# A change to a kernel

A Trainium2 kernel in raw Bass. Each change is traced through the code before it is run; then its result is given, and at the end why.

## The inputs

From the reference program:

~~~python
kernel_name = 'mk_decoder_postln_d2_seqx_r8_5334b3'
~~~

The reference program's inputs, by name, type and shape:

~~~text
x: float32 [16, 128, 256]
ctx_2048: float32 [16, 128, 256]
L0_attn_W: float32 [512, 256]
L0_attn_b: float32 [512]
L0_xattn_ssm_kernel: float32 [16, 256]
L0_xattn_D: float32 [16]
L0_ffn_select_weight: float32 [8, 256, 8]
L0_ffn_select_mean_diff: float32 [8, 256]
L0_ffn_imp_center: float32 [8]
L0_ffn_imp_slope: float32 [8]
L0_ffn_lora_update: float32 [8, 256, 8]
L0_ffn_lora_degen: float32 [8, 256, 8]
L0_ffn_bias_w: float32 [8, 256]
L0_ffn_debias_w: float32 [8, 256]
L1_attn_Wq: float32 [256, 256]
L1_attn_Wk: float32 [64, 256]
L1_attn_Wv: float32 [64, 256]
L1_attn_Wo: float32 [256, 256]
L1_xattn_ln_w: float32 [256]
L1_xattn_ln_b: float32 [256]
L1_xattn_wq: float32 [2048, 256]
L1_xattn_wq_scale: float32 []
L1_xattn_q_in_scale: float32 [256]
L1_xattn_wqx: float32 [2048, 256]
L1_xattn_wqx_scale: float32 []
L1_xattn_qx_in_scale: float32 [256]
L1_xattn_wk: float32 [1024, 256]
L1_xattn_wk_scale: float32 []
L1_xattn_k_in_scale: float32 [256]
L1_xattn_wv: float32 [1024, 256]
L1_xattn_wv_scale: float32 []
L1_xattn_v_in_scale: float32 [256]
L1_xattn_w_kv_x: float32 [2048, 256]
L1_xattn_qln_w: float32 [128]
L1_xattn_qln_b: float32 [128]
L1_xattn_kln_w: float32 [128]
L1_xattn_kln_b: float32 [128]
L1_xattn_qxln_w: float32 [128]
L1_xattn_qxln_b: float32 [128]
L1_xattn_kxln_w: float32 [128]
L1_xattn_kxln_b: float32 [128]
L1_xattn_wproj: float32 [256, 4096]
L1_xattn_proj_w_scale: float32 []
L1_xattn_proj_in_scale: float32 []
L1_xattn_proj_smooth: float32 [4096]
L1_ffn_w_gate: float32 [256, 8]
L1_ffn_w1: float32 [8, 256, 512]
L1_ffn_w3: float32 [8, 256, 512]
L1_ffn_w2: float32 [8, 512, 256]
~~~

## The kernel

This version passes the check below. Parts that the changes do not touch are left out, as marked.

~~~python
import numpy as np
import concourse.bass as bass
from concourse import mybir
from contextlib import ExitStack
F32, F32R, BF16 = mybir.dt.float32, mybir.dt.float32r, mybir.dt.bfloat16
I32, U16 = mybir.dt.int32, mybir.dt.uint16
ACT = mybir.ActivationFunctionType
ALU = mybir.AluOpType
AX = mybir.AxisListType
B, S, C = 16, 128, 256
P = 128
CB = C // P
TOK = B * S
# ... lines 14 to 17 left out
CH, CD = 16, 8
NE0, NS0 = 8, 8
SEL, UPD = NE0 * NS0, NE0 * NS0
FW = SEL + UPD + NE0
HQ, HKV, HD = 16, 4, 16
G, D = 8, 128
UW = 4 * D
# ... lines 25 to 29 left out
E, I = 8, 512
# ... lines 31 to 46 left out
        self.eng, self.sem, self.base, self.n, self.i, self.per = eng, sem, 0, 0, None, 0
# ... lines 48 to 85 left out
def build(nc, io, stop=99):
    ctx = ExitStack()
    with ctx:
        held = []
        def sem(name):
            held.append(nc.alloc_semaphore(name=name))
            return held[-1]
# ... lines 93 to 97 left out
        def sbuf(c, name, shape, dt):
            return c.enter_context(nc.sbuf_tensor(name, shape, dt))
        X = sbuf(ctx, "X", [P, B, C], F32)
        XT = sbuf(ctx, "XT", [P, CB, TOK], F32)
        small = sbuf(ctx, "small", [P, NSMALL], F32)
        ident = sbuf(ctx, "ident", [P, P], F32)
# ... lines 104 to 145 left out
def norm_layer(tag, nc, io, sem, sbuf, X, XT, small, ident, ps, col, cols, from_channels=False,
# ... lines 147 to 149 left out
    ctx = ExitStack()
    HB = B // 2
    with ctx:
        st = stats if stats is not None else sbuf(ctx, tag + "_st", [P, B, 6], F32)
        total, diff, var, rstd, shift, power = (sbuf(ctx, f"{tag}_m{k}", [P, B], F32) for k in range(6))
        s_tok = sem(tag + "_tok")
        s_var = sem(tag + "_var")
        s_rstd = sem(tag + "_rstd")
# ... lines 158 to 162 left out
        s_cst = sem(tag + "_cst")
# ... lines 164 to 172 left out
        with nc.Block() as block:
# ... lines 174 to 191 left out
            def _(pe):
# ... lines 193 to 211 left out
                if back:
                    for tg in range(NTG):
                        half, odd = tg // 2, tg % 2
# ... lines 215 to 229 left out
            def _(act):
                def evacuate(tg):
                    for k in range(CB):
                        act.wait_ge(s_back, tg * 2 + k + 1)
                        out, bank = XT[:, k, tg * W512:(tg + 1) * W512], ps[tg * 2 + k][:, :]
                        if affine:
                            ins = act.activation(out, bank, ACT.Identity, bias=col(affine[1], k), scale=col(affine[0], k))
                        else:
                            ins = act.activation(out, bank, ACT.Copy)
# ... lines 239 to 259 left out
            def _(dve):
                link = Links(dve, s_link)
                def statistics(half):
                    if through:
                        dve.wait_ge(d_in[half], 16)
                    if stats is None:
                        for b in range(half * HB, half * HB + HB):
                            if from_channels and b % 2 == 0:
                                dve.wait_ge(s_tok, b // 2 + 1)
                            ins = dve.bn_stats(st[:, b, :], tile(b))
# ... lines 270 to 293 left out
    ctx = ExitStack()
# ... lines 295 to 360 left out
def conv_layer(ct, d_c, nc, io, sem, sbuf, X, XT, small, ident, ps, col, cols):
    ctx = ExitStack()
    with ctx:
# ... lines 364 to 366 left out
        kv = sbuf(ctx, "kv", [P, 2, CB, W512], F32)
        prod = sbuf(ctx, "prod", [P, CB, W512], F32)
        d_t = [sem(f"b_dt{k}") for k in range(4)]
        s_rev, s_tz, s_kv, s_mm, s_prod, s_red, s_add = (sem("b_" + n) for n in
                                                        ("rev", "tz", "kv", "mm", "prod", "red", "add"))
        HB = B // 2
# ... lines 373 to 377 left out
        with nc.Block() as block:
# ... lines 379 to 388 left out
            def _(pool):
# ... lines 390 to 394 left out
                def products(u):
                    if u.before(2):
                        pool.wait_ge(s_mm, u.n - 1)
                    half = (u.g % 2) * HB
                    for k in range(CB):
                        c = ct_v[:, k, half:half + HB, bass.ds(head(u) * CD, CD)]
                        ins = pool.tensor_tensor(kv[:, u.g % 2, k, :].rearrange("p (b j i) -> p b j i", j=CD, i=CD),
# ... lines 402 to 419 left out
            def _(dve):
# ... lines 421 to 427 left out
                def queries(u):
                    dve.wait_ge(s_mm, u.n + 1)
                    half = (u.g % 2) * HB
# ... lines 431 to 446 left out
def routed_layer(nc, io, sem, sbuf, X, XT, small, ident, ps, col, cols):
    ctx = ExitStack()
    with ctx:
# ... lines 450 to 453 left out
        cst = sbuf(ctx, "cst", [P, FW], F32)
        ones = sbuf(ctx, "c_ones", [P, P], F32)
        prio = sbuf(ctx, "prio", [P, NE0], F32)
        u_ = sbuf(ctx, "u_", [P, B, SEL + UPD], F32)
# ... lines 458 to 460 left out
        sc = sbuf(ctx, "sc", [P, B, NE0], F32)
# ... lines 462 to 471 left out
        s_one, s_pr, s_cm, s_cst, s_mm, s_u, s_z, s_ex, s_mk, s_t, s_te, s_o, s_x, s_link = (
# ... lines 473 to 475 left out
        with nc.Block() as block:
# ... lines 477 to 488 left out
            def _(pool):
                pool.memset(ones[:, :], 1.0)
                for n in range(NE0):
                    ins = pool.memset(prio[:, n:n + 1], float(NE0 - n))
# ... lines 493 to 526 left out
            def _(act):
                for b in range(B):
                    ins = act.activation(sq[:, b, :], X[:, b, :], ACT.Square, accum_out=xx[:, b:b + 1])
# ... lines 530 to 537 left out
            def _(dve):
# ... lines 539 to 552 left out
                for q in range(B // 2):
# ... lines 554 to 557 left out
                    ins = dve.tensor_copy(xm[:, 2 * q:2 * q + 2, :], bank[:, :, SEL + UPD:FW])
# ... lines 559 to 584 left out
                for h in range(2):
                    bs = slice(h * 8, h * 8 + 8)
                    ins = dve.tensor_tensor(mk[:, bs, 0:UPD].rearrange("p b (n s) -> p b n s", s=NS0),
# ... lines 588 to 596 left out
def causal_layer(row_stats, quant, nc, io, sem, sbuf, X, XT, small, ident, ps, col, cols):
    ctx = ExitStack()
    with ctx:
        QB = HQ // HKV
# ... lines 601 to 608 left out
        qt = sbuf(ctx, "qt_", [P, 2, QB * P], F32)
        kd = sbuf(ctx, "kd", [P, 2, HKV, P], F32)
        v = sbuf(ctx, "d_v", [P, 2, HKV, HD + 1], F32)
        neg = sbuf(ctx, "neg", [P, 2, HKV], F32)
        sb_ = sbuf(ctx, "sb_", [P, 2, HKV, P], F32)
        pt = sbuf(ctx, "pt_", [P, 2, HKV, P], F32)
        rec = sbuf(ctx, "rec", [P, QB, HKV], F32)
# ... lines 616 to 620 left out
        (s_cst, s_xs, s_mm, s_q, s_k, s_s, s_mx, s_sub, s_ex, s_tp, s_cp, s_c, s_rc, s_cn, s_ct, s_cc, s_o, s_x) = (
            sem("d_" + n) for n in ("cst", "xs", "mm", "q", "k", "s", "mx", "sub", "ex", "tp", "cp", "c", "rc", "cn",
                                    "ct", "cc", "o", "x"))
        bQ, bK, bS, bT, bC, bF = ps[0], ps[1], ps[2:4], ps[4:6], ps[6], ps[7]
        PEEL = 2
        PER = 2 * QB
        def batch(u):
            return u.b * 2 + u.g // QB
        with nc.Block() as block:
# ... lines 630 to 653 left out
            def _(pe):
# ... lines 655 to 676 left out
                def scores(u):
# ... lines 678 to 722 left out
            def _(act):
# ... lines 724 to 730 left out
                def queries(u):
# ... lines 732 to 737 left out
                    act.activation(qt[:, par, :], bQ[:, :], ACT.Copy).then_inc(s_q, 1)
                def exps(u):
                    act.wait_ge(s_sub, u.n + 1)
                    act.activation(sb_[:, u.g % 2, :, :], sb_[:, u.g % 2, :, :], ACT.Exp,
                                   scale=float(HD) ** -0.5).then_inc(s_ex, 1)
                def turned(u):
                    act.wait_ge(s_tp, u.n + 1)
                    if u.before(2):
                        act.wait_ge(s_c, u.n - 1)
                    act.activation(pt[:, u.g % 2, :, :], bT[u.g % 2][:, :].rearrange("p (h k) -> p h k", h=HKV),
                                   ACT.Copy).then_inc(s_cp, 1)
                def context(u):
# ... lines 750 to 752 left out
                    act.wait_ge(s_o, batch(u) + 1)
                    act.activation(cxt[:, :, :], bF[:, 0:C].rearrange("p (k s) -> p k s", k=CB),
                                   ACT.Copy).then_inc(s_cc, 1)
# ... lines 756 to 766 left out
            def _(dve):
                dve.sem_inc(s_x, 1)
                quant.constants(dve, col, cols).then_inc(s_const, 1)
                dve.wait_ge(s_const, 1)
                dve.wait_ge(s_cst, 4)
# ... lines 772 to 783 left out
                def maxima(u):
                    dve.wait_ge(s_s, u.n + 1)
                    bank = bS[u.g % 2][:, :].rearrange("p (h k) -> p h k", h=HKV)
                    dve.tensor_reduce(neg[:, u.g % 2, :], bank, AX.X, ALU.max).then_inc(s_mx, 1)
                    dve.wait_ge(s_mx, u.n + 1)
                    if u.before(2):
                        dve.wait_ge(s_tp, u.n - 1)
                    dve.tensor_tensor(sb_[:, u.g % 2, :, :], bank,
                                      neg[:, u.g % 2, :].unsqueeze(2).to_broadcast([P, HKV, P]),
                                      ALU.subtract).then_inc(s_sub, 1)
                def normal(u):
# ... lines 795 to 799 left out
                    dve.reciprocal(rec[:, :, :], c[:, :, :, HD]).then_inc(s_rc, 1)
# ... lines 801 to 806 left out
                def residual(u):
# ... lines 808 to 810 left out
                    dve.wait_ge(s_o, b + 2)
                    x = X[:, bass.ds(b, 1), :].rearrange("p a c -> p (a c)")
                    dve.tensor_tensor(x, x, bF[:, C:2 * C], ALU.add).then_inc(s_x, 1)
                def statistics(u):
                    if u.g % QB == QB - 1:
                        b = batch(u)
                        dve.wait_ge(s_x, b + 2)
# ... lines 818 to 825 left out
                dve.wait_ge(s_x, B + 1)
class Weights:
# ... lines 828 to 855 left out
    def scale(self, act, w, i):
# ... lines 857 to 862 left out
        for a, z, j in parts:
            ins = act.activation(raw[:, a:z], raw[:, a:z], ACT.Copy, scale=self.quant.fold[:, j, k:k + 1])
        if parts:
            ins.then_inc(self.s_scl, 1)
        else:
            act.sem_inc(self.s_scl, 1)
    def sums(self, dve, w, i):
# ... lines 870 to 874 left out
        dve.tensor_reduce(mean, self.raw(w, i)[:, 0:heads * D].rearrange("p (h d) -> p h d", d=D), AX.X, ALU.add
                          ).then_inc(self.s_sum, 1)
        dve.wait_ge(self.s_sum, self.count(w, i))
        dve.tensor_scalar(mean, mean, -1.0 / D, None, ALU.mult).then_inc(self.s_avg, 1)
    def centre(self, dve, w, i):
        heads = self.heads(w, i)
        dve.wait_ge(self.s_avg, self.count(w, i))
        hd = self.raw(w, i)[:, 0:heads * D].rearrange("p (h d) -> p h d", d=D)
        dve.tensor_tensor(hd, hd, self.mean[:, 0:heads].unsqueeze(2).to_broadcast([P, heads, D]), ALU.add
                          ).then_inc(self.s_ctr, 1)
    def high(self, act, w, i):
        act.wait_ge(self.s_ctr, self.count(w, i))
        act.activation(self.quant.whi[:, w % 2, i // CB, i % CB, :], self.raw(w, i), ACT.Copy).then_inc(self.s_hi, 1)
    def low(self, pool, w, i):
        pool.wait_ge(self.s_hi, self.count(w, i))
        pool.tensor_tensor(self.quant.wlo[:, w % 2, i // CB, i % CB, :], self.raw(w, i),
                           self.quant.whi[:, w % 2, i // CB, i % CB, :].bitcast(F32), ALU.subtract).then_inc(self.s_lo, 1)
    def rows_high(self, act, w, i):
        act.wait_ge(self.d_p, 16 * (w - self.first) + 16)
        act.activation(self.quant.phi[:, w % 2, i, :, :], self.raw_rows(w, i), ACT.Copy).then_inc(self.s_phi, 1)
    def rows_low(self, pool, w, i):
        pool.wait_ge(self.s_phi, self.count(w, i, 2))
        pool.tensor_tensor(self.quant.plo[:, w % 2, i, :, :], self.raw_rows(w, i),
                           self.quant.phi[:, w % 2, i, :, :].bitcast(F32), ALU.subtract).then_inc(self.s_plo, 1)
class Quant:
    def __init__(self, ctx, sbuf):
        self.whi = sbuf(ctx, "whi", [P, 2, 2, CB, UW], F32R)
        self.wlo = sbuf(ctx, "wlo", [P, 2, 2, CB, UW], F32R)
# ... lines 903 to 909 left out
    def constants(self, dve, col, cols):
# ... lines 911 to 915 left out
        for h, names in enumerate((("qw", "qb", "kw", "kb"), ("qxw", "qxb", "kxw", "kxb"))):
            for j, name in enumerate(names):
                k = (float(D) ** -0.5 if j < 2 else 1.0) * (1.0 if j % 2 else float(D) ** 0.5)
                ins = dve.tensor_scalar(self.aff[:, h, j:j + 1], col(name), k, None, ALU.mult)
        return ins
# ... lines 921 to 923 left out
    ctx = ExitStack()
# ... lines 925 to 932 left out
def round_codes(ctx, xq, quant, nc, io, sem, sbuf, X, XT, small, ident, ps, col, cols):
# ... lines 934 to 938 left out
    p2 = sbuf(ctx, "p20", [P, 2, TOK], BF16)
# ... lines 940 to 942 left out
    s_y, s_clamp, s_power, s_magic, s_signs, s_z, s_acted, s_copied = (
        sem("e_" + n) for n in ("y", "clamp", "power", "magic", "signs", "z", "acted", "copied"))
# ... lines 945 to 948 left out
    with nc.Block() as block:
# ... lines 950 to 958 left out
        def _(pe):
            pe.wait_ge(s_signs, 4)
            for n in range(N):
                for q in range(TILES):
# ... lines 963 to 970 left out
                    pe.matmul(bank(n, q), minus[:, :], m[:, n % 2, at], start=False, stop=True).then_inc(s_z, 1)
        @block.scalar
        def _(act):
            def scaled(n):
                if n >= 3:
                    act.wait_ge(s_z, (n - 2) * TILES)
                act.activation(y[:, n % 3, :], XT[:, n % CB, :], ACT.Copy,
                               scale=quant.inv[:, n // CB, n % CB:n % CB + 1]).then_inc(s_y, 1)
            scaled(0)
            scaled(1)
            for n in range(N):
                if n + 2 < N:
                    scaled(n + 2)
                for q in range(BY_ACT):
                    act.wait_ge(s_z, n * TILES + q + 1)
                    act.activation(code(n, q), bank(n, q), ACT.Copy).then_inc(s_acted, 1)
            act.wait_ge(s_acted, N * BY_ACT)
        @block.vector
        def _(dve):
            halves = [slice(h * HALF, (h + 1) * HALF) for h in range(2)]
            def round_up(n):
                dve.wait_ge(s_y, n + 1)
                for h in halves:
                    dve.tensor_scalar(y[:, n % 3, h], y[:, n % 3, h], FP8_MAX, -FP8_MAX, ALU.min, ALU.max).then_inc(s_clamp, 1)
                for i, h in enumerate(halves):
                    dve.wait_ge(s_clamp, 2 * n + i + 1)
                    dve.tensor_scalar(p2[:, n % 2, h].bitcast(U16), y[:, n % 3, h].bitcast(U16), 0x7F80, None,
                                      ALU.bitwise_and).then_inc(s_power, 1)
                if n >= 2:
                    dve.wait_ge(s_z, (n - 1) * TILES)
                for i, h in enumerate(halves):
                    dve.wait_ge(s_power, 2 * n + i + 1)
                    dve.tensor_scalar(m[:, n % 2, h], p2[:, n % 2, h], FP8_MIN_NORMAL, ROUND, ALU.max, ALU.mult
                                      ).then_inc(s_magic, 1)
            def copied(n):
                for q in range(BY_ACT, TILES):
                    dve.wait_ge(s_z, n * TILES + q + 1)
# ... lines 1008 to 1014 left out
class Pair:
    def __init__(self, n):
        self.n, self.w, self.b = n, n // B, n % B
        self.cross, self.p = divmod(self.w, PAIRS)
        self.slot, self.par, self.place = self.w % 2, n % 2, n % 4
def in_steps(stages):
    units = 2 * PAIRS * B
    for step in range(units + max(lag for _, lag in stages)):
        for stage, lag in stages:
            if 0 <= step - lag < units:
                stage(Pair(step - lag))
def attention(xq, row_stats, quant, nc, io, sem, sbuf, X, XT, small, ident, ps, col, cols):
    ctx = ExitStack()
    QW = 2 * D
    HEADS = 4
    UNITS = 2 * PAIRS * B
    SELF = PAIRS * B
    KEYS, VALUES, CROSS = 1, 2, 3
    CHI, CLO = 0, 1
    invsm, aff, pscale = quant.invsm, quant.aff, quant.pscale
    whi, wlo, phi, plo = quant.whi, quant.wlo, quant.phi, quant.plo
    with ctx:
        weights = Weights("aw_", quant, 1, io, sem, sbuf, ctx)
        raw = sbuf(ctx, "raw_context", [P, 2, CB, S], F32)
        stat = sbuf(ctx, "stat", [P, 2, 18], F32)
# ... lines 1040 to 1050 stand in the diff
        tot = sbuf(ctx, "tot", [P, 2, HEADS], F32)
        rec = sbuf(ctx, "rec_", [P, 2, HEADS], F32)
        y = sbuf(ctx, "y", [P, 2, HEADS * S], BF16)
        m = sbuf(ctx, "m", [P, 2, HEADS * S], BF16)
# ... lines 1055 to 1064 stand in the diff
        def context(u, after):
            b = u.n - (SELF - B) - after
            return b if 0 <= b < B else None
        def piece(u, first, every, count):
            i, off = divmod(u.b - first, every)
            return i if u.w + 1 < 2 * PAIRS and off == 0 and 0 <= i < count else None
        with nc.Block() as block:
            @block.sync
            def _(sp):
                def load_weights(u):
                    if piece(u, 1, 1, 1) is not None:
                        weights.load(sp, u.w + 1)
                        weights.load_rows(sp, u.w + 1)
                def load_context(u):
                    b = context(u, 1)
                    if b is None:
                        return
                    if b >= 2:
                        sp.wait_ge(s_clo, b - 1)
                    sp.dma_start(raw[:, b % 2, :, :], io["ctxT"].rearrange("(k p) n -> p k n", p=P)[
                        :, :, b * S:(b + 1) * S]).then_inc(d_c[b % 2], 16)
# ... lines 1086 to 1092 stand in the diff
                    if u.w and u.b == 0:
                        pe.wait_ge(weights.s_lo, weights.count(u.w, CB - 1))
                    x = columns(CROSS if u.cross else 0, u.b)
                    for k in range(CB):
                        pe.matmul(bQ[:, :], x[:, k, :], whi[:, u.slot, 0, k, :], start=(k == 0), stop=False)
                        mm = pe.matmul(bQ[:, :], x[:, k, :], wlo[:, u.slot, 0, k, :], start=False, stop=(k == CB - 1))
                    mm.then_inc(s_q, 1)
# ... lines 1100 to 1105 stand in the diff
                        if u.p == 0:
                            pe.wait_ge(s_clo, u.b + 1)
                        hi, lo = columns(CHI, u.b), columns(CLO, u.b)
                        for k in range(CB):
                            pe.matmul(bKV[:, :], hi[:, k, :], whi[:, u.slot, 1, k, :], start=(k == 0), stop=False)
                            pe.matmul(bKV[:, :], hi[:, k, :], wlo[:, u.slot, 1, k, :], start=False, stop=False)
                            mm = pe.matmul(bKV[:, :], lo[:, k, :], whi[:, u.slot, 1, k, :], start=False, stop=(k == CB - 1))
                    else:
                        for a, e, j in ((0, QW, KEYS), (QW, UW, VALUES)):
                            x = columns(j, u.b)
                            for k in range(CB):
                                pe.matmul(bKV[:, a:e], x[:, k, :], whi[:, u.slot, 1, k, a:e], start=(k == 0), stop=False)
                                mm = pe.matmul(bKV[:, a:e], x[:, k, :], wlo[:, u.slot, 1, k, a:e], start=False,
                                               stop=(k == CB - 1))
                    mm.then_inc(s_kv, 1)
                def turn_q(u):
                    pe.wait_ge(s_qn, u.n + 1)
                    if u.n >= 1:
                        pe.wait_ge(s_qt, u.n)
                    for h in range(HEADS):
                        mm = pe.transpose(bTQ[:, h * S:(h + 1) * S], qn[:, u.par, h, :], ident[:, :])
                    mm.then_inc(s_tq, 1)
                def turn_k(u):
                    pe.wait_ge(s_kvn, u.n + 1)
# ... lines 1130 to 1136 stand in the diff
                    pe.wait_ge(s_kt, u.n + 1)
                    if u.n >= 1:
                        pe.wait_ge(s_ex, u.n)
                    for h in range(HEADS):
                        mm = pe.matmul(bS[:, h * S:(h + 1) * S], qkt[:, u.par, h, :], qkt[:, u.par, HEADS + h // 2, :],
                                       start=True, stop=True)
                    mm.then_inc(s_sc, 1)
# ... lines 1144 to 1160 stand in the diff
                    if u.n >= 1:
                        pe.wait_ge(s_x, u.n)
                    if u.w and u.b == 0:
                        pe.wait_ge(weights.s_plo, weights.count(u.w, 1, 2))
                    for h in range(HEADS):
                        for part in (phi, plo):
# ... lines 1167 to 1174 stand in the diff
                    b = context(u, 3)
                    if b is None:
                        return
                    act.wait_ge(d_c[b % 2], 16 * (b // 2) + 16)
                    act.wait_ge(s_kv, SELF - B + b + 1)
                    act.activation(columns(CHI, b), raw[:, b % 2, :, :], ACT.Copy).then_inc(s_chi, 1)
                def prepare(u):
                    i = piece(u, 3, 1, PIECES)
                    if i is not None:
                        weights.scale(act, u.w + 1, i)
                    i = piece(u, 7, 2, PIECES)
                    if i is not None:
                        if u.w:
                            act.wait_ge(s_kv, u.w * B)
                        weights.high(act, u.w + 1, i)
                    i = piece(u, 10, 2, 2)
                    if i is not None:
                        if u.w:
                            act.wait_ge(s_w, u.w * B)
                        weights.rows_high(act, u.w + 1, i)
                def turned_q(u):
                    act.wait_ge(s_tq, u.n + 1)
                    if u.n >= 2:
                        act.wait_ge(s_sc, u.n - 1)
                    a = aff[:, u.cross, :]
                    act.activation(qkt[:, u.par, 0:HEADS, :], bTQ[:, :].rearrange("p (h s) -> p h s", h=HEADS),
                                   ACT.Identity, bias=a[:, 1:2], scale=a[:, 0:1]).then_inc(s_qt, 1)
                def turned_k(u):
                    act.wait_ge(s_tk, u.n + 1)
                    if u.n >= 2:
                        act.wait_ge(s_sc, u.n - 1)
# ... lines 1206 to 1211 stand in the diff
                        act.wait_ge(s_tp, u.n - 1)
                    for h in range(HEADS):
                        ins = act.activation(pr[:, u.par, h, :], bS[:, h * S:(h + 1) * S], ACT.Exp,
                                             bias=neg[:, u.par, h:h + 1], accum_out=tot[:, u.par, h:h + 1])
                    ins.then_inc(s_ex, 1)
                def turned_p(u):
# ... lines 1218 to 1224 stand in the diff
                        act.wait_ge(s_t, u.n - 1)
                    for h in range(HEADS):
                        head = HEADS * u.w + h
# ... lines 1228 to 1240 stand in the diff
                        return
                    pool.wait_ge(s_chi, b + 1)
                    pool.tensor_tensor(columns(CLO, b), raw[:, b % 2, :, :], columns(CHI, b).bitcast(F32),
                                       ALU.subtract).then_inc(s_clo, 1)
                def prepare(u):
                    i = piece(u, 7, 2, PIECES)
                    if i is not None:
                        if u.w:
                            pool.wait_ge(s_kv, u.w * B)
                        weights.low(pool, u.w + 1, i)
                    i = piece(u, 10, 2, 2)
                    if i is not None:
                        if u.w:
                            pool.wait_ge(s_w, u.w * B)
# ... lines 1255 to 1267 stand in the diff
                                       rec[:, u.par, :].unsqueeze(2).to_broadcast([P, HEADS, S]), ALU.mult).then_inc(s_pn, 1)
                def rounded(u):
                    pool.wait_ge(s_t, u.n + 1)
# ... lines 1271 to 1303 stand in the diff
                        dve.wait_ge(s_ex, u.n - 1)
                    dve.tensor_reduce(neg[:, u.par, :], bS[:, :].rearrange("p (h s) -> p h s", h=HEADS),
                                      AX.X, ALU.max, negate=True).then_inc(s_neg, 1)
                def reciprocals(u):
                    dve.wait_ge(s_ex, u.n + 1)
                    if u.n >= 2:
                        dve.wait_ge(s_pn, u.n - 1)
                    dve.reciprocal(rec[:, u.par, :], tot[:, u.par, :]).then_inc(s_rec, 1)
                def clamp(u):
                    dve.wait_ge(s_y, u.n + 1)
                    dve.tensor_scalar(y[:, u.par, :], y[:, u.par, :], FP8_MAX, -FP8_MAX, ALU.min, ALU.max).then_inc(s_yc, 1)
                def power(u):
                    dve.wait_ge(s_yc, u.n + 1)
                    if u.n >= 2:
                        dve.wait_ge(s_z, u.n - 1)
                    dve.tensor_scalar(m[:, u.par, :].bitcast(U16), y[:, u.par, :].bitcast(U16), 0x7F80, None,
                                      ALU.bitwise_and).then_inc(s_p2, 1)
                def magic(u):
                    dve.wait_ge(s_p2, u.n + 1)
                    dve.tensor_scalar(m[:, u.par, :], m[:, u.par, :], FP8_MIN_NORMAL, ROUND, ALU.max, ALU.mult).then_inc(s_m, 1)
                def rounding(u):
                    dve.wait_ge(s_m, u.n + 1)
                    dve.tensor_tensor(t[:, u.par, :], y[:, u.par, :], m[:, u.par, :], ALU.add).then_inc(s_t, 1)
                def residual(u):
                    dve.wait_ge(s_w, u.n + 1)
                    dve.scalar_tensor_tensor(X[:, u.b, :], bW[:, 0:C], pscale[:, 0:1], X[:, u.b, :], ALU.mult, ALU.add
                                             ).then_inc(s_x, 1)
                    if u.w == 2 * PAIRS - 1:
                        dve.wait_ge(s_x, u.n + 1)
                        dve.bn_stats(row_stats[:, u.b, :], X[:, u.b, :])
                def prepare(u):
                    i = piece(u, 5, 2, PIECES)
                    if i is not None:
                        weights.sums(dve, u.w + 1, i)
# ... lines 1338 to 1345 stand in the diff
        self.gate = sbuf(ctx, "moe_gate", [P, CB, E], F32)
        self.low = sbuf(ctx, "w_low", [P, 2, E, 2 * I], F32R)
        self.high = sbuf(ctx, "w_high", [P, 2, E, 2 * I], F32R)
        self.w2 = sbuf(ctx, "w2", [P, E, 2 * I], F32)
        self.up_loaded = nc.alloc_semaphore(name="experts_up_loaded")
        self.w2_loaded = nc.alloc_semaphore(name="experts_w2_loaded")
    def load_up(self, sp, io, experts):
        for e in experts:
            for i, name in enumerate(("w1", "w3")):
# ... lines 1355 to 1362 left out
def moe_layer(experts, nc, io, sem, sbuf, X, XT, small, ident, ps, col, cols):
    ctx = ExitStack()
# ... lines 1365 to 1369 left out
    with ctx:
        spare = XT[:, :, :].rearrange("p k n -> p (k n)")
        HB = B // 2
        taken = HB * ROW
        xrow = [spare[:, 0:taken].rearrange("p (b c) -> p b c", b=HB),
                sbuf(ctx, "f_xrow", [P, HB, ROW], F32)[:, :, :]]
        buf = []
        for n, inner in ((B, E),) * 7 + ((E, B), (1, E * B), (1, P), (1, P), (NT + 1, E)):
            buf.append(spare[:, taken:taken + n * inner].rearrange("p (b e) -> p b e", e=inner))
            taken += n * inner
        lg, ex, p_, one, two, mask, pos, count, all_ones, tri, ones, past = buf
        all_ones, tri, ones = all_ones[:, 0, :], tri[:, 0, :], ones[:, 0, :]
        h, ht = (spare[:, i * 2 * I:(i + 1) * 2 * I].rearrange("p (b c) -> p b c", b=2) for i in range(2))
# ... lines 1383 to 1404 left out
        (s_hi, s_lo, s_xh, s_cst, s_row, s_xrow, s_th, s_d, s_ex, s_mask, s_cnt, s_rows, s_own, s_xt, s_xe, s_up, s_si, s_mu, s_ht,
         s_he, s_y, s_wr, s_wt, s_ye, s_go, s_link) = (sem("f_" + n) for n in (
             "hi", "lo", "xh", "cst", "row", "xrow", "th", "d", "ex", "mask", "cnt", "rows", "own", "xt", "xe", "up", "si", "mu",
             "ht", "he", "y", "wr", "wt", "ye", "go", "link"))
        bX, bU, bH, bY = ps[0], (ps[1:3], ps[3:5]), ps[5], ps[6:8]
        PER, PEEL = 3, 2
        TURN_X, UP, DOWN, ADD = 2, 3, 4, 5
        def slot(u):
            return u.b_par * PER + u.g
        with nc.Block() as block:
# ... lines 1415 to 1428 left out
            def _(pe):
                pe.wait_ge(s_cst, 4)
# ... lines 1431 to 1444 left out
                def turn_x(u):
# ... lines 1446 to 1448 left out
                    for k in range(CB):
                        mm = pe.transpose(bX[:, k * P:(k + 1) * P], xin[:, slot(u), k * P:(k + 1) * P], ident[:, :])
# ... lines 1451 to 1465 left out
                def turn_h(u):
# ... lines 1467 to 1469 left out
                    for j in range(IB):
                        mm = pe.transpose(bH[:, j * P:(j + 1) * P], h[:, slot(u) % 2, j * P:(j + 1) * P], ident[:, :])
                    mm.then_inc(s_ht, 1)
                def down(u):
                    place = (u.g + DOWN) % PER
                    if u.peeled and u.n == NT - 1 and place == 0:
                        place = PER
# ... lines 1477 to 1479 left out
                    for j in range(IB):
                        mm = pe.matmul(bY[slot(u) % 2][:, 0:C], ht[:, slot(u) % 2, j * P:(j + 1) * P],
                                       w2[:, bass.ds(expert[place], 1), j * C:(j + 1) * C], start=(j == 0), stop=(j == IB - 1))
                    mm.then_inc(s_y, 1)
                skewed(pe, NT // PER, PER, [(load_experts, UP), (turn_h, DOWN), (turn_x, TURN_X), (up, UP), (down, DOWN)], PEEL)
            @block.scalar
            def _(act):
# ... lines 1487 to 1489 left out
                act.activation(ex[:, :, :], p_[:, :, :], ACT.Exp, scale=SOFTCAP).then_inc(s_ex, 1)
                for b in range(B):
                    act.activation(xrow[b // HB][:, b % HB, 0:C], X[:, b, :], ACT.Copy).then_inc(s_xrow, 1)
                act.wait_ge(d_init, 16)
                act.wait_ge(experts.up_loaded, 16 * 2 * E)
                for e in range(0, E, PIECE):
                    for i in range(2):
                        act.activation(high[:, i, e:e + PIECE, :], low[:, i, e:e + PIECE, :].bitcast(F32), ACT.Copy
                                       ).then_inc(s_hi, 1)
                def turned_x(u):
# ... lines 1500 to 1502 left out
                    act.activation(xhi[:, slot(u) % 2, :], bX[:, 0:C], ACT.Copy).then_inc(s_xh, 1)
# ... lines 1504 to 1508 left out
                def turned_h(u):
                    act.wait_ge(s_ht, u.n + 1)
                    if u.before(2):
                        act.wait_ge(s_y, u.n - 1)
                    act.activation(ht[:, slot(u) % 2, :], bH[:, :], ACT.Copy).then_inc(s_he, 1)
                skewed(act, NT // PER, PER, [(turned_h, DOWN), (turned_x, TURN_X), (silu, UP)], PEEL)
            @block.gpsimd
            def _(pool):
# ... lines 1517 to 1519 left out
                for half, rows_ in enumerate(xrow):
                    pool.iota(rows_[:, :, ROW_ID].bitcast(I32), pattern=[[P, HB]], base=half * HB * P, channel_multiplier=1
                              ).then_inc(s_row, 1)
                for n in range(E):
                    ins = pool.memset(prio[:, n:n + 1], float(E - n))
                ins.then_inc(s_cst, 1)
                pool.memset(ones[:, :], 1.0).then_inc(s_cst, 1)
                pool.memset(tri[:, :], 1.0).then_inc(s_cst, 1)
                pool.wait_ge(s_cst, 3)
                pool.affine_select(out=tri[:, :], in_=tri[:, :], compare_op=ALU.is_ge, fill=0.0,
                                   base=-1, pattern=[[1, P]], channel_multiplier=-1).then_inc(s_cst, 1)
# ... lines 1531 to 1551 left out
            def _(dve):
# ... lines 1553 to 1558 left out
                dve.wait_ge(s_cst, 1)
                dve.wait_ge(s_row, 2)
                link(dve.tensor_reduce(mx[:, :], lg[:, :, :], AX.X, ALU.max))
                dve.tensor_tensor(p_[:, :, :], lg[:, :, :], over(mx[:, :]), ALU.subtract).then_inc(s_d, 1)
                dve.wait_ge(s_ex, 1)
# ... lines 1564 to 1575 left out
                dve.tensor_tensor(mask[:, :, :], one[:, :, :], two[:, :, :], ALU.add).then_inc(s_mask, 1)
# ... lines 1577 to 1607 left out
                for e in range(0, E, PIECE):
                    for i in range(2):
                        dve.wait_ge(s_hi, e // PIECE * 2 + i + 1)
                        dve.tensor_tensor(low[:, i, e:e + PIECE, :], low[:, i, e:e + PIECE, :].bitcast(F32),
                                          high[:, i, e:e + PIECE, :].bitcast(F32), ALU.subtract).then_inc(s_lo, 1)
# ... lines 1613 to 1631 left out
                def result(u):
                    dve.wait_ge(s_wt, u.n + 1)
                    dve.wait_ge(s_y, u.n + 1)
# ... lines 1635 to 1639 left out
def _launch_arrays(i):
# ... lines 1641 to 1654 left out
    ctx = a["ctx_2048"].reshape(TOK, C)
# ... lines 1656 to 1664 left out
    QB, PAD = HQ // HKV, P // HKV
# ... lines 1666 to 1674 left out
    kv = a[n + "w_kv_x"].reshape(2, G * D, C)
# ... lines 1676 to 1695 left out
~~~

## The check

Each version is built for the chip and then run in the instruction-level simulator with its race detector on. The run must end, and the outputs must be finite and agree with the reference within bounds. A version can fail by a data race, a semaphore race, a deadlock, NaN or inf, wrong values, a read of memory that it has not written, or a refusal by the build. The simulator fills memory that was never written with NaN and refuses most reads of bytes that still belong to an earlier tile.

## Change 1, to the kernel above

~~~diff
--- before.py
+++ after.py
@@ -1040,11 +1040,14 @@
         var = sbuf(ctx, "var", [P, 2, 6], F32)
         half = sbuf(ctx, "half", [P, 6], F32)
         deps = sbuf(ctx, "deps", [P, 6], F32)
-        rstd = sbuf(ctx, "rstd", [P, 2, 8], F32)
+        rstd = sbuf(ctx, "rstd", [P, 2, 6], F32)
         spare = XT[:, :, :].rearrange("p k n -> p (k n)")
         qn = spare[:, 0:2 * UW].rearrange("p (i h d) -> p i h d", i=2, h=HEADS)
-        kvn = spare[:, 2 * UW:6 * UW].rearrange("p (i h d) -> p i h d", i=4, h=HEADS)
-        pt = spare[:, 6 * UW:8 * UW].rearrange("p (i n) -> p i n", i=2)
+        kn = spare[:, 2 * UW:3 * UW].rearrange("p (i h d) -> p i h d", i=2, h=2)
+        vhi = sbuf(ctx, "vhi", [P, 4, 2, D], F32R)
+        vlo = sbuf(ctx, "vlo", [P, 4, 2, D], F32R)
+        pthi = sbuf(ctx, "pthi", [P, 2, HEADS * S], F32R)
+        ptlo = sbuf(ctx, "ptlo", [P, 2, HEADS * S], F32R)
         qkt = sbuf(ctx, "qkt", [P, 2, HEADS + 2, S], F32)
         neg = sbuf(ctx, "neg_", [P, 2, HEADS], F32)
         pr = sbuf(ctx, "pr_", [P, 2, HEADS, S], F32)
@@ -1055,10 +1058,10 @@
         t = sbuf(ctx, "t", [P, 2, HEADS * S], F32)
         z = sbuf(ctx, "z", [P, 2, HEADS * S], F32R)
         d_c = [sem(f"u_dc{k}") for k in range(2)]
-        names = ("cst", "chi", "clo", "q", "kv", "stat", "var", "rstd", "qn", "kvn", "tq", "tk", "qt", "kt", "sc", "neg",
-                 "ex", "rec", "pn", "tp", "pt", "o", "y", "yc", "p2", "m", "t", "z", "w", "x")
-        (s_cst, s_chi, s_clo, s_q, s_kv, s_stat, s_var, s_rstd, s_qn, s_kvn, s_tq, s_tk, s_qt, s_kt, s_sc, s_neg,
-         s_ex, s_rec, s_pn, s_tp, s_pt, s_o, s_y, s_yc, s_p2, s_m, s_t, s_z, s_w, s_x) = (sem(f"u_{n}") for n in names)
+        names = ("cst", "chi", "clo", "q", "kv", "stat", "kstat", "var", "rstd", "qn", "kvn", "tq", "tk", "qt", "kt", "sc", "neg",
+                 "ex", "rec", "pn", "tp", "pt", "ptl", "vh", "vl", "o", "y", "yc", "p2", "m", "t", "z", "w", "x")
+        (s_cst, s_chi, s_clo, s_q, s_kv, s_stat, s_kstat, s_var, s_rstd, s_qn, s_kvn, s_tq, s_tk, s_qt, s_kt, s_sc, s_neg,
+         s_ex, s_rec, s_pn, s_tp, s_pt, s_ptl, s_vh, s_vl, s_o, s_y, s_yc, s_p2, s_m, s_t, s_z, s_w, s_x) = (sem(f"u_{n}") for n in names)
         bQ, bKV, bTQ, bTK, bS, bR, bO, bW = ps
         def columns(j, b):
             return xq[:, j, :, b * S:(b + 1) * S]
@@ -1086,7 +1089,7 @@
                 in_steps([(load_weights, 0), (load_context, 0)])
             @block.tensor
             def _(pe):
-                pe.wait_ge(s_cst, 3)
+                pe.wait_ge(s_cst, 2)
                 def queries(u):
                     if u.n >= 1:
                         pe.wait_ge(s_qn, u.n)
@@ -1100,6 +1103,7 @@
                 def keys_values(u):
                     if u.n >= 1:
                         pe.wait_ge(s_kvn, u.n)
+                        pe.wait_ge(s_vl, u.n)
                     if u.w and u.b == 0:
                         pe.wait_ge(weights.s_lo, weights.count(u.w, PIECES - 1))
                     if u.cross:
@@ -1130,7 +1134,7 @@
                     if u.n >= 1:
                         pe.wait_ge(s_kt, u.n)
                     for h in range(2):
-                        mm = pe.transpose(bTK[:, h * S:(h + 1) * S], kvn[:, u.place, h, :], ident[:, :])
+                        mm = pe.transpose(bTK[:, h * S:(h + 1) * S], kn[:, u.par, h, :], ident[:, :])
                     mm.then_inc(s_tk, 1)
                 def scores(u):
                     pe.wait_ge(s_qt, u.n + 1)
@@ -1144,17 +1148,20 @@
                 def turn_p(u):
                     pe.wait_ge(s_pn, u.n + 1)
                     if u.n >= 1:
-                        pe.wait_ge(s_pt, u.n)
+                        pe.wait_ge(s_ptl, u.n)
                     for h in range(HEADS):
                         mm = pe.transpose(bR[:, h * S:(h + 1) * S], pr[:, u.par, h, :], ident[:, :])
                     mm.then_inc(s_tp, 1)
                 def values(u):
-                    pe.wait_ge(s_pt, u.n + 1)
+                    pe.wait_ge(s_ptl, u.n + 1)
+                    pe.wait_ge(s_vl, u.n + 1)
                     if u.n >= 1:
                         pe.wait_ge(s_y, u.n)
                     for w in range(2):
                         two = slice(w * 2 * S, (w + 1) * 2 * S)
-                        mm = pe.matmul(bO[:, two], kvn[:, u.place, 2 + w, :], pt[:, u.par, two], start=True, stop=True)
+                        pe.matmul(bO[:, two], vhi[:, u.place, w, :], pthi[:, u.par, two], start=True, stop=False)
+                        pe.matmul(bO[:, two], vhi[:, u.place, w, :], ptlo[:, u.par, two], start=False, stop=False)
+                        mm = pe.matmul(bO[:, two], vlo[:, u.place, w, :], pthi[:, u.par, two], start=False, stop=True)
                     mm.then_inc(s_o, 1)
                 def output(u):
                     pe.wait_ge(s_z, u.n + 1)
@@ -1167,8 +1174,8 @@
                             mm = pe.matmul(bW[:, 0:C], z[:, u.par, h * S:(h + 1) * S], part[:, u.slot, h // 2, h % 2, :],
                                            start=(h == 0 and part is phi), stop=(h == HEADS - 1 and part is plo))
                     mm.then_inc(s_w, 1)
-                in_steps([(queries, 0), (keys_values, 0), (turn_p, 3), (turn_q, 1), (output, 5), (turn_k, 1), (values, 3),
-                          (scores, 1)])
+                in_steps([(output, 6), (values, 4), (scores, 2), (keys_values, 0), (queries, 0), (turn_p, 3), (turn_k, 1),
+                          (turn_q, 1)])
             @block.scalar
             def _(act):
                 def context_high(u):
@@ -1206,6 +1213,12 @@
                     a = aff[:, u.cross, :]
                     act.activation(qkt[:, u.par, HEADS:HEADS + 2, :], bTK[:, 0:2 * S].rearrange("p (h s) -> p h s", h=2),
                                    ACT.Identity, bias=a[:, 3:4], scale=a[:, 2:3]).then_inc(s_kt, 1)
+                def values_high(u):
+                    act.wait_ge(s_kstat, u.n + 1)
+                    if u.n >= 4:
+                        act.wait_ge(s_o, u.n - 3)
+                    act.activation(vhi[:, u.place, :, :], bKV[:, QW:UW].rearrange("p (h d) -> p h d", h=2), ACT.Copy
+                                   ).then_inc(s_vh, 1)
                 def exps(u):
                     act.wait_ge(s_neg, u.n + 1)
                     if u.n >= 2:
@@ -1218,7 +1231,7 @@
                     act.wait_ge(s_tp, u.n + 1)
                     if u.n >= 2:
                         act.wait_ge(s_o, u.n - 1)
-                    act.activation(pt[:, u.par, :], bR[:, :], ACT.Copy).then_inc(s_pt, 1)
+                    act.activation(pthi[:, u.par, :], bR[:, :], ACT.Copy).then_inc(s_pt, 1)
                 def scaled(u):
                     act.wait_ge(s_o, u.n + 1)
                     if u.n >= 2:
@@ -1228,13 +1241,13 @@
                         ins = act.activation(y[:, u.par, h * S:(h + 1) * S], bO[:, h * S:(h + 1) * S], ACT.Copy,
                                              scale=invsm[:, head:head + 1])
                     ins.then_inc(s_y, 1)
-                in_steps([(turned_q, 2), (turned_k, 2), (prepare, 0), (context_high, 0), (scaled, 4), (exps, 2), (turned_p, 3)])
+                in_steps([(turned_k, 1), (values_high, 0), (turned_q, 1), (scaled, 3), (prepare, 0), (context_high, 0),
+                          (exps, 1), (turned_p, 2)])
             @block.gpsimd
             def _(pool):
                 pool.memset(half[:, :], -0.5).then_inc(s_cst, 1)
-                pool.memset(rstd[:, :, :], 1.0).then_inc(s_cst, 1)
                 pool.memset(deps[:, :], D * LN_EPS).then_inc(s_cst, 1)
-                pool.wait_ge(s_cst, 3)
+                pool.wait_ge(s_cst, 2)
                 def context_low(u):
                     b = context(u, 4)
                     if b is None:
@@ -1255,13 +1268,14 @@
                         weights.rows_low(pool, u.w + 1, i)
                 def deviation(u):
                     pool.wait_ge(s_stat, u.n + 1)
+                    pool.wait_ge(s_kstat, u.n + 1)
                     v = var[:, u.par, :]
                     pool.tensor_tensor(v, stat[:, u.par, 2:18:3], deps[:, :], ALU.add).then_inc(s_var, 1)
                     pool.wait_ge(s_var, u.n + 1)
                     if u.n >= 2:
                         pool.wait_ge(s_qn, u.n - 1)
                         pool.wait_ge(s_kvn, u.n - 1)
-                    pool.tensor_tensor(rstd[:, u.par, 0:6], v, half[:, :], ALU.pow).then_inc(s_rstd, 1)
+                    pool.tensor_tensor(rstd[:, u.par, :], v, half[:, :], ALU.pow).then_inc(s_rstd, 1)
                 def normalise(u):
                     pool.wait_ge(s_rec, u.n + 1)
                     pool.tensor_tensor(pr[:, u.par, :, :], pr[:, u.par, :, :],
@@ -1271,33 +1285,46 @@
                     if u.n >= 2:
                         pool.wait_ge(s_w, u.n - 1)
                     pool.tensor_tensor(z[:, u.par, :], t[:, u.par, :], m[:, u.par, :], ALU.subtract).then_inc(s_z, 1)
-                in_steps([(rounded, 5), (deviation, 0), (prepare, 0), (context_low, 0), (normalise, 2)])
+                in_steps([(prepare, 0), (context_low, 0), (normalise, 3), (rounded, 5), (deviation, 0)])
             @block.vector
             def _(dve):
-                dve.wait_ge(s_cst, 3)
+                dve.wait_ge(s_cst, 2)
                 def query_statistics(u):
                     dve.wait_ge(s_q, u.n + 1)
                     if u.n >= 2:
                         dve.wait_ge(s_var, u.n - 1)
                     for h in range(2):
                         two = bQ[:, h * QW:(h + 1) * QW].rearrange("p (h d) -> p d h", h=2)
-                        dve.bn_stats(stat[:, u.par, 6 * h:6 * h + 6], two)
+                        ins = dve.bn_stats(stat[:, u.par, 6 * h:6 * h + 6], two)
+                    ins.then_inc(s_stat, 1)
                 def key_statistics(u):
                     dve.wait_ge(s_kv, u.n + 1)
+                    if u.n >= 2:
+                        dve.wait_ge(s_var, u.n - 1)
                     two = bKV[:, 0:QW].rearrange("p (h d) -> p d h", h=2)
-                    dve.bn_stats(stat[:, u.par, 12:18], two).then_inc(s_stat, 1)
+                    dve.bn_stats(stat[:, u.par, 12:18], two).then_inc(s_kstat, 1)
                 def apply_q(u):
                     dve.wait_ge(s_rstd, u.n + 1)
                     if u.n >= 2:
                         dve.wait_ge(s_tq, u.n - 1)
                     dve.tensor_tensor(qn[:, u.par, :, :], bQ[:, :].rearrange("p (h d) -> p h d", h=HEADS),
                                       rstd[:, u.par, 0:4].unsqueeze(2).to_broadcast([P, HEADS, D]), ALU.mult).then_inc(s_qn, 1)
-                def apply_kv(u):
+                def apply_k(u):
                     dve.wait_ge(s_rstd, u.n + 1)
-                    if u.n >= 4:
-                        dve.wait_ge(s_o, u.n - 3)
-                    dve.tensor_tensor(kvn[:, u.place, :, :], bKV[:, :].rearrange("p (h d) -> p h d", h=HEADS),
-                                      rstd[:, u.par, 4:8].unsqueeze(2).to_broadcast([P, HEADS, D]), ALU.mult).then_inc(s_kvn, 1)
+                    dve.wait_ge(s_vh, u.n + 1)
+                    if u.n >= 2:
+                        dve.wait_ge(s_tk, u.n - 1)
+                    dve.tensor_tensor(kn[:, u.par, :, :], bKV[:, 0:QW].rearrange("p (h d) -> p h d", h=2),
+                                      rstd[:, u.par, 4:6].unsqueeze(2).to_broadcast([P, 2, D]), ALU.mult).then_inc(s_kvn, 1)
+                def values_low(u):
+                    dve.wait_ge(s_vh, u.n + 1)
+                    dve.tensor_tensor(vlo[:, u.place, :, :], bKV[:, QW:UW].rearrange("p (h d) -> p h d", h=2),
+                                      vhi[:, u.place, :, :].bitcast(F32), ALU.subtract).then_inc(s_vl, 1)
+                def turned_p_low(u):
+                    dve.wait_ge(s_pt, u.n + 1)
+                    if u.n >= 2:
+                        dve.wait_ge(s_o, u.n - 1)
+                    dve.tensor_tensor(ptlo[:, u.par, :], bR[:, :], pthi[:, u.par, :].bitcast(F32), ALU.subtract).then_inc(s_ptl, 1)
                 def maxima(u):
                     dve.wait_ge(s_sc, u.n + 1)
                     if u.n >= 2:
@@ -1338,8 +1365,9 @@
                     i = piece(u, 6, 2, PIECES)
                     if i is not None:
                         weights.centre(dve, u.w + 1, i)
-                in_steps([(apply_kv, 1), (maxima, 2), (query_statistics, 0), (clamp, 4), (key_statistics, 0), (power, 4),
-                          (magic, 4), (reciprocals, 2), (rounding, 4), (residual, 5), (prepare, 0), (apply_q, 0)])
+                in_steps([(values_low, 1), (apply_k, 1), (apply_q, 1), (maxima, 2), (residual, 6), (key_statistics, 0),
+                          (clamp, 4), (power, 4), (query_statistics, 0), (magic, 4), (reciprocals, 2), (turned_p_low, 3),
+                          (rounding, 4), (prepare, 0)])
                 dve.wait_ge(s_x, UNITS)
 class Experts:
     def __init__(self, ctx, sbuf, nc):
~~~

### Trace

1. The diff, hunk by hunk.
   - Buffers: `rstd` shrinks to 6 columns. `kvn` and `pt` leave `spare`. `kn` takes `spare[2*UW:3*UW]`, and `vhi`, `vlo`, `pthi`, `ptlo` are new F32R tensors.
   - Semaphores: `kstat`, `ptl`, `vh`, `vl` are added.
   - PE prologue: waits `s_cst` 2 instead of 3. `keys_values` also waits `s_vl`.
   - `turn_k` reads `kn[:, u.par]`. `turn_p` and `values` wait `s_ptl`, and `values` also `s_vl`. `values` becomes three matmuls per half of `bO`.
   - PE order: output 6, values 4, scores 2, keys_values 0, queries 0, turn_p 3, turn_k 1, turn_q 1.
   - ACT: `values_high` is new and `turned_p` writes `pthi`. Order: turned_k 1, values_high 0, turned_q 1, scaled 3, prepare 0, context_high 0, exps 1, turned_p 2.
   - Pool: one memset is removed and `deviation` also waits `s_kstat`. Order: prepare 0, context_low 0, normalise 3, rounded 5, deviation 0.
   - DVE: statistics get separate semaphores; `apply_k`, `values_low`, `turned_p_low` are new. Order: values_low 1, apply_k 1, apply_q 1, maxima 2, residual 6, key_statistics 0, clamp 4, power 4, query_statistics 0, magic 4, reciprocals 2, turned_p_low 3, rounding 4, prepare 0.

2. Shapes and constants. UW = 512, so `kn` has 512 floats for 2·2·128 = 512. The two remaining memsets raise `s_cst` to 2, and PE, Pool and DVE all wait for 2. The six `rstd` columns are all written by the `pow` over six `var` columns, so the removed fill of 1.0 for columns 6 and 7 has no reader left.

3. Space. `vhi` and `vlo` take 4·2·128·4 = 4096 bytes each, and `pthi` and `ptlo` 2·512·4 = 4096 each, so about 16 KiB per partition is added. The other allocations are partly left out, so no total can be formed.

4. Do two engines meet in bank `bKV`? `key_statistics(n)` reads it first and raises `s_kstat`. ACT `values_high` waits for that, and DVE `values_low` and `apply_k` both wait `s_vh`. PE `keys_values(n)` waits `s_kvn` and `s_vl` at n. Each hand-over in the bank is covered by a wait.

5. Bank `bR`: ACT `turned_p` reads after `s_tp`, DVE `turned_p_low` after `s_pt`, and the next `turn_p` waits `s_ptl` at n. For `bO`, the second half's `start=True` clears written-bits of a first half whose group is already complete, which the Trainium skill's PSUM page says changes bits and not data. `scaled` reads only after `s_o`, and the next `values` waits `s_y`.

6. Slot reuse. `vhi` place n%4 is rewritten after `s_o` reaches n-3, which is `values(n-4)`. `vlo` inherits that through `s_vh`. `pthi` and `ptlo` wait `s_o` n-1, which is `values(n-2)`. `kn` waits `s_tk` n-1, which is `turn_k(n-2)`. All match their depths.

7. First trips of the new orders. At step 0 PE runs `keys_values(0)` and `queries(0)`; DVE runs both statistics; ACT runs `values_high(0)`; Pool runs `deviation(0)`. At step 1 DVE runs `values_low(0)`, `apply_k(0)`, `apply_q(0)`; PE passes `s_kvn`, `s_vl`, `s_qn` at 1 and later turns K and Q. ACT turns them at its step 1, and its `exps(0)` waits `s_neg` 1 from DVE step 2, which needs PE `scores(0)` at step 2. That holds no cycle: PE reaches step 2 with `s_qt` and `s_kt` raised earlier in ACT step 1.

8. Does moving `scaled` before `prepare` on ACT matter? At ACT step s, `scaled(s-3)` waits `s_o` for s-2, raised by PE `values(s-3)`, which has lag 4 and stands in PE step s+1. Without prepared pieces this still moves: `values(s-3)` depends on `turned_p(s-3)` at ACT step s-1, on `turn_p(s-3)` at PE step s and on `normalise(s-3)` at Pool step s. Nothing in that chain needs ACT past `turned_q(s-1)` in step s.

9. Now take a step with a weight piece: n = 7, w = 0, b = 7. In ACT and Pool alike, `piece(u, 7, 2, PIECES)` gives divmod(0, 2) = (0, 0). The guard `u.w + 1 < 2 * PAIRS` holds because a cross half exists, so 2·PAIRS is at least 2. PIECES is at least 1, since `PIECES - 1` indexes the last piece. Both engines therefore do piece 0 of w = 1.

10. Pool step 7 starts with `prepare(7)`. `weights.low` runs `pool.wait_ge(self.s_hi, self.count(w, i))`, and `s_hi` is raised by ACT's `weights.high`. The body of `count` is left out, but `sums` and `centre` use the same count as the number of finished pieces, so the first piece needs its own increment. ACT issues that in its own `prepare(7)`, in ACT step 7, after `scaled(4)`.

11. What does `scaled(4)` wait for?
   - `act.wait_ge(s_o, 5)`: raised by `values(4)`, at PE step 8.
   - `values(4)` waits `s_ptl` 5: `turned_p_low(4)`, at DVE step 7.
   - That waits `s_pt` 5: `turned_p(4)`, the last stage of ACT step 6.
   - That waits `s_tp` 5: `turn_p(4)`, at PE step 7.
   - That waits `s_pn` 5: `normalise(4)`, at Pool step 7, behind Pool's `prepare(7)`.

   Pool `prepare(7)` thus waits on an ACT instruction queued behind one that needs Pool `normalise(4)`. ACT does not even leave `turned_p(4)` at the end of step 6.

12. Can one of the engines go past its wait? The skill's PSUM page has ScalarE and GpSimdE queues as strict FIFO, and each wait stands in its engine's program order. `normalise` has raised `s_pn` only through unit 3 (Pool step 6), giving 4 against the needed 5. No other printed line raises `s_pn` or this `s_hi`.

13. The old order did not close this ring: ACT had `prepare` before `scaled`, and Pool's `normalise` had lag 2, so `normalise(4)` stood in step 6. The rows piece at b = 10 pairs `rows_high` and `rows_low` in one step and would form the same ring. `context_low` uses offset 4 against ACT's 3, one step later, and does not.

14. Weighing. The banks, slot reuse and constants close on printed waits. The ring at step 7 depends on no timing: Pool waits for ACT's `s_hi`, ACT for PE's `s_tp`, and PE for Pool's `s_pn`. It is met in the first weight set before any output is complete. The remaining alternative is a refusal for the extra 16 KiB, which no printed total supports. The forecast is a deadlock.

Verdict before the run: it deadlocks (chance of passing: 3 in 100).

### Result

The version deadlocked.

~~~text
DeadlockException: Deadlock detected!
simulate(): machine quiescent with 7 timeline(s) still parked — deadlock:
  Core 0: ACT waits for PE, PE waits for PL, PL waits for ACT.
  The program has branches, so an instruction said to be still to come may never run.
  Core 0: ACT is stuck at I-11575 (EventSemaphore, just before kernel.py:1234): u_tp (Sem156) is 4 and must be >= 5. PE I-4549 (Matmult, kernel.py:1153) would add 1, but comes 4 instructions after I-4545, where PE is stuck; 123 more instructions would add to it.
  Core 0: PE is stuck at I-4545 (EventSemaphore, just before kernel.py:1153): u_pn (Sem155) is 4 and must be >= 5. PL I-14802 (TensorTensor, kernel.py:1281) would add 1, but comes 1 instruction after I-14800, where PL is stuck; 123 more instructions would add to it.
  Core 0: PL is stuck at I-14800 (TensorTensor, kernel.py:890): aw_hi (Sem130) is 0 and must be >= 1. ACT I-11593 (Activation, kernel.py:887) would add 1, but comes 13 instructions after I-11575, where ACT is stuck; 27 more instructions would add to it.
  Core 0: DVE is stuck at I-16623 (EventSemaphore, just before kernel.py:1327): u_pt (Sem157) is 4 and must be >= 5. ACT I-11576 (Activation, kernel.py:1234) would add 1, but comes 1 instruction after I-11575, where ACT is stuck; 123 more instructions would add to it.
  Core 0: SP is stuck at I-4195 (DMACopy, kernel.py:847): aw_lo (Sem131) is 0 and must be >= 4. PL I-14800 (TensorTensor, kernel.py:890) would add 1, but PL is stuck at it; 27 more instructions would add to it.
~~~

## Trying a fix

Steps 10 and 11 found this ring: Pool's `prepare(7)` holds PL at `aw_hi` 0 of 1, `normalise(4)` behind it leaves PE at `u_pn` 4 of 5, and `turned_p(4)` leaves ACT at `u_tp` 4 of 5. Moving `prepare` last also covers step 13's rows.

~~~diff
--- before.py
+++ after.py
@@ -1286,5 +1286,5 @@
                         pool.wait_ge(s_w, u.n - 1)
                     pool.tensor_tensor(z[:, u.par, :], t[:, u.par, :], m[:, u.par, :], ALU.subtract).then_inc(s_z, 1)
-                in_steps([(prepare, 0), (context_low, 0), (normalise, 3), (rounded, 5), (deviation, 0)])
+                in_steps([(context_low, 0), (normalise, 3), (rounded, 5), (deviation, 0), (prepare, 0)])
             @block.vector
             def _(dve):
~~~

Pool now issues `normalise(4)` and `rounded(2)` before waiting for `s_hi`. PE step 8 needs both: `output(2)` stands before `values(4)`, which frees ACT's `scaled(4)` and then its `prepare(7)`. `deviation(7)` needs only DVE and PE work that ACT step 6 permits. No count or space changes. The remaining risks are a left-out wait in `Weights` and an ordering hazard after step 7 that the deadlock hid; the printed slot waits close. Chance of passing: 88 in 100.

The patched version passed the check.

The run confirms that the simulated program ends without a race and agrees with the reference; the patched version was not run on a chip. The patch cures the fault: no wait is dropped and every stage keeps its lag. It gives up only the place of Pool's weight pieces ahead of `context_low`, `normalise`, `rounded` and `deviation` in a step. `rows_low` moves with the same line, so no second edit is due.

## Why change 1 failed

The deciding rule comes from the code plus the Trainium skill's PSUM page: the ScalarE and GpSimdE queues are strict FIFO, and matmuls run in program order, so an engine parked at a wait issues nothing behind it. Before the change, Pool's `normalise` had lag 2, so `normalise(4)` stood in Pool step 6, ahead of `prepare(7)`. ACT's `turned_p` had lag 3, so `turned_p(4)` stood in ACT step 7, behind ACT's `prepare(7)`. Either one alone keeps the reported ring open; the change moved both. A chip would likely hang on the same waits (not run), so this is more than a checker's objection.

The trace in hindsight. Steps 10 and 11 decided it, and the message bears them out. Step 13 is wrong in part of its reason: ACT's `prepare` standing before `scaled` does not keep the reported ring open, since ACT stopped at `turned_p(4)` in step 6, ahead of both stages of step 7. It also leaves out the old lag 3 of `turned_p`. In step 14, "before any output is complete" holds for the kernel's result but not for the PE stage `output`, which stands ahead of `turn_p(4)` in step 7 and had run for units 0 and 1. Step 10 inferred the first count from other callers because the body of `count` is left out; the message settles it as 1. Step 3 could not form a space total; the simulator ran a built program, so space did not stop it. Step 13's second ring, at the rows piece with b = 10, was never reached in the failing run; in the patched version `rows_low` stands behind that step's `normalise` and `rounded`, and the run ends.

To carry over. When stages of a skewed pipeline are reordered or given new lags, take a step in which the occasional stage (here a weight piece) really fires, and follow each wait to its producer's place in that producer's own queue. A stage that waits on another engine must not stand ahead of an instruction which that engine, directly or through others, needs before it can raise the awaited count.
